# A change to a kernel

A Trainium2 kernel in Tile for eight cores. Each change is traced through the code before it is run; then its result is given, and at the end why.

## The inputs

From the reference program:

~~~python
kernel_name = 'mk_flamingo_gated_d1_seqx_r8_923132'
~~~

The reference program's inputs, by name, type and shape, before any split over the cores:

~~~text
x: bfloat16 [32, 64, 512]
ctx_4096: bfloat16 [32, 64, 512]
mask_1x1xSxS2_ff0: bfloat16 [1, 1, 64, 64]
g_xattn: bfloat16 [1]
g_ffn: bfloat16 [1]
L0_xattn_Wq: bfloat16 [4096, 512]
L0_xattn_Wk: bfloat16 [1024, 512]
L0_xattn_Wv: bfloat16 [1024, 512]
L0_xattn_Wo: bfloat16 [512, 4096]
L0_xattn_q_norm_w: bfloat16 [128]
L0_xattn_k_norm_w: bfloat16 [128]
L0_ffn_gate_w: bfloat16 [16, 512]
L0_ffn_w_gate_up: bfloat16 [16, 256, 512]
L0_ffn_w_down: bfloat16 [16, 512, 128]
L0_ffn_shared_w_gate_up: bfloat16 [1024, 512]
L0_ffn_shared_w_down: bfloat16 [512, 512]
~~~

## The kernel

This version passes the check below.

~~~python
from concourse import mybir
from concourse.masks import make_identity
import concourse.bass as bass
from concourse.libnrt import ArmIdentity
from concourse.kernels.custom_comms.operand import get_peer_info
BF = mybir.dt.bfloat16
F32 = mybir.dt.float32
FH = mybir.dt.float16
ALU = mybir.AluOpType
ACT = mybir.ActivationFunctionType
AX = mybir.AxisListType
PSUM = bass.MemoryType.PSUM
def input_shard_spec():
    C = ("core_a", "core_b", "hbm")
    return {
        "x": (C, None, None),
        "ctx_4096": (C, None, None),
        "L0_xattn_Wq": (C, None),
        "L0_xattn_Wv": (C, None),
        "L0_xattn_Wo": (None, C),
        "L0_ffn_w_gate_up": (C, None, None),
        "L0_ffn_w_down": (C, None, None),
        "L0_ffn_shared_w_gate_up": (C, None),
        "L0_ffn_shared_w_down": (C, None),
    }
def kernel(tc, ins, outs):
    nc = tc.nc
    out = outs[0]
    x, ctx = ins["x"], ins["ctx_4096"]
    Wq, Wk, Wv, Wo = (ins["L0_xattn_" + n] for n in ("Wq", "Wk", "Wv", "Wo"))
    GU, DN = ins["L0_ffn_w_gate_up"], ins["L0_ffn_w_down"]
    SGU, SD, GW = ins["L0_ffn_shared_w_gate_up"], ins["L0_ffn_shared_w_down"], ins["L0_ffn_gate_w"]
    mask = ins["mask_1x1xSxS2_ff0"]
    groups = [list(range(8))]
    NG = 8
    with (
        tc.sbuf_pool(name="per", bufs=1) as per,
        tc.sbuf_pool(name="wk", bufs=2) as wk,
        tc.tile_pool(name="psA", bufs=2, space=PSUM) as psA,
        tc.tile_pool(name="psB", bufs=1, space=PSUM) as psB,
    ):
        early_cm = tc.sbuf_pool(name="early", bufs=1)
        early = early_cm.__enter__()
        ctx_n = early.tile([128, 2, 512], BF, name="ctx_n")
        x_n = per.tile([128, 2, 512], BF, name="x_n")
        wq_n = early.tile([128, 4, 512], BF, name="wq_n")
        wk_n = early.tile([128, 8, 512], BF, name="wk_n")
        wv_n = early.tile([128, 512], BF, name="wv_n")
        wo_n = early.tile([128, 4, 512], BF, name="wo_n")
        gu_n = early.tile([128, 4, 512], BF, name="gu_n")
        dn_n = early.tile([128, 2, 4, 128], BF, name="dn_n")
        sgu_n = early.tile([128, 512], BF, name="sgu_n")
        sd_n = early.tile([64, 512], BF, name="sd_n")
        gw_n = early.tile([16, 512], BF, name="gw_n")
        maskt = per.tile([128, 64], BF, name="maskt")
        nw = per.tile([128, 2], BF, name="nw")
        gts = per.tile([128, 2], BF, name="gts")
        ctx_r = ctx[:, :, :].rearrange("(t b) s d -> (b s) t d", b=2)
        x_r = x[:, :, :].rearrange("(t b) s d -> (b s) t d", b=2)
        wk_r = Wk[:, :].rearrange("(a p) f -> p a f", p=128)
        nc.sync.dma_start(out=wq_n[:], in_=Wq[:, :].rearrange("(a p) f -> p a f", p=128))
        nc.scalar.dma_start(out=ctx_n[:], in_=ctx_r)
        nc.sync.dma_start(out=wk_n[:, 0:4, :], in_=wk_r[:, 0:4, :])
        nc.scalar.dma_start(out=x_n[:], in_=x_r)
        nc.sync.dma_start(out=wk_n[:, 4:8, :], in_=wk_r[:, 4:8, :])
        nc.sync.dma_start(out=wv_n[:], in_=Wv[:, :])
        with nc.allow_non_contiguous_dma(reason="tiny"):
            nc.sync.dma_start(out=nw[:, 0:1], in_=ins["L0_xattn_q_norm_w"][:].unsqueeze(1))
            nc.sync.dma_start(out=nw[:, 1:2], in_=ins["L0_xattn_k_norm_w"][:].unsqueeze(1))
        ET = mybir.EngineType
        order_cm = tc.manual_schedule(engines={ET.PE, ET.Activation, ET.DVE, ET.Pool})
        order_cm.__enter__()
        ident = per.tile([128, 128], BF, name="ident")
        make_identity(nc, ident[:])
        ones1 = per.tile([128, 1], BF, name="ones1")
        nc.vector.memset(ones1[:], 1.0)
        mhalf = per.tile([128, 8], F32, name="mhalf")
        nc.vector.memset(mhalf[:], -0.5)
        identh = per.tile([128, 128], FH, name="identh")
        nc.vector.tensor_copy(out=identh[:], in_=ident[:])
        iota = per.tile([128, 16], F32, name="iota")
        nc.gpsimd.iota(iota[:], [[1, 16]], base=0, channel_multiplier=0, allow_small_or_imprecise_dtypes=True)
        ptz = [per.tile([128, 2, 4, 128], FH, name=f"ptz{i}") for i in range(2)]
        rot = [0]
        inatt = []
        def big(shape, dt, name):
            if inatt:
                return psB.tile(shape, dt, name=name, tag="op", bufs=2)
            rot[0] = (rot[0] + 1) % 6
            if rot[0] < 2:
                return psA.tile(shape, dt, name=name, tag="big")
            if rot[0] < 4:
                return psB.tile(shape, dt, name=name, tag="op", bufs=2)
            return psB.tile(shape, dt, name=name, tag=("sp", "pt")[rot[0] - 4])
        def evac(out_ap, in_ap, eng):
            if eng == "v":
                return nc.vector.tensor_copy(out=out_ap, in_=in_ap)
            return nc.scalar.copy(out=out_ap, in_=in_ap)
        def tr4(dst, src, eng, dt=BF, rows=128):
            ps = big([128, 4, rows], dt, "ps_tr")
            for kb in range(4):
                nc.tensor.transpose(ps[:, kb, :], src[:, kb * 128:(kb + 1) * 128], (ident if dt == BF else identh)[0:rows, 0:rows])
            return evac(dst, ps[:], eng)
        def tr8(T, col, srcs, eng, dt=BF):
            ps = big([128, 2, 4, 128], dt, "ps_tr")
            for a in range(2):
                for kb in range(4):
                    nc.tensor.transpose(ps[:, a, kb, :], srcs[a][:, kb * 128:(kb + 1) * 128], (ident if dt == BF else identh)[:])
            return evac(T[:, :, col:col + 256].rearrange("p k (a f) -> p a k f", f=128), ps[:], eng)
        wq_t = [early.tile([128, 4, 256], BF, name=f"wq_t{h}") for h in range(2)]
        wo_t = [early.tile([128, 2, 512], BF, name=f"wo_t{h}") for h in range(2)]
        wv_t = early.tile([128, 4, 128], BF, name="wv_t")
        gu_t = per.tile([128, 4, 512], BF, name="gu_t")
        m_t = per.tile([128, 1792], BF, name="m_t")
        wq_all = [per.tile([128, 8, 4, 256], BF, name=f"wq_all{h}") for h in range(2)]
        wo_all = [per.tile([128, 8, 2, 512], BF, name=f"wo_all{h}") for h in range(2)]
        wkT = early.tile([128, 4, 1024], BF, name="wkT")
        wvT = early.tile([128, 8, 4, 128], BF, name="wvT")
        ctxT = early.tile([128, 4, 256], BF, name="ctxT")
        xT = per.tile([128, 4, 256], FH, name="xT")
        gT = per.tile([128, 4, 16], BF, name="gT")
        def gather(cc, dst, src, sem):
            return cc.remote_dma_broadcast_einops(dst, src, remote_sem=sem, repeat="R p f -> S p R f")
        def prep_wq(h):
            for a in range(2):
                g = tr4(wq_t[h][:, :, a * 128:(a + 1) * 128], wq_n[:, 2 * h + a, :], "vs"[a])
            return g
        def prep_wo(h):
            for j in range(2):
                ps = big([128, 4, 128], BF, "ps_wo")
                for a in range(4):
                    nc.tensor.transpose(ps[:, a, :], wo_n[:, a, (2 * h + j) * 128:(2 * h + j + 1) * 128], ident[:])
                evac(wo_t[h][:, j, :], ps[:].rearrange("p a f -> p (a f)"), "vs"[j])
        def after(load, dep):
            tc.add_manual_dep(load.ins, dep.ins.name, mybir.DependencyInfo(mybir.DependencyClass.Sync, mybir.DependencyReason.DATA), reason="dma queue order")
        cc_cm = tc.collective(replica_groups=groups, shared_outs=[wq_all[0][:], wq_all[1][:], wo_all[0][:], wo_all[1][:], wvT[:]], sems=5)
        cc = cc_cm.__enter__()
        def send(i, dst, src):
            inc = gather(cc, dst, src, cc.sems[i])
            cc.wait_inc(cc.sems[i], inc, acquire=[dst])
        def send_wq(h):
            send((0, 2)[h], wq_all[h][:].rearrange("p r k f -> p r (k f)"), wq_t[h][:].rearrange("p k f -> p (k f)"))
        def send_wo(h):
            send(3 + h, wo_all[h][:].rearrange("p r h f -> p r (h f)"), wo_t[h][:].rearrange("p h f -> p (h f)"))
        prep_wq(0)
        send_wq(0)
        gate0 = prep_wq(1)
        d = nc.sync.dma_start(out=wo_n[:], in_=Wo[:, :].rearrange("(a p) f -> p a f", p=128))
        after(d, gate0)
        mask2 = mask[:, :, :, :].rearrange("a b q k -> (a b q) k")
        for h in range(2):
            d = nc.sync.dma_start(out=maskt[h * 64:h * 64 + 64, :], in_=mask2)
            after(d, gate0)
        with nc.allow_non_contiguous_dma(reason="tiny"):
            for g, n in enumerate(("g_xattn", "g_ffn")):
                d = nc.sync.dma_start(out=gts[:, g:g + 1], in_=ins[n][:].unsqueeze(0).broadcast_to([128, 1]))
                after(d, gate0)
        for i in range(2):
            nc.gpsimd.memset(ptz[i][:], 0.0)
        def ln_stats(src):
            st = wk.tile([128, 6], F32, name="st")
            mv = wk.tile([128, 2], F32, name="mv")
            rs = wk.tile([128, 1], F32, name="rs")
            nc.vector.bn_stats(out=st[:], in_=src)
            nc.vector.bn_aggr(out=mv[:], in_=st[:])
            nc.vector.tensor_scalar(out=rs[:], in0=mv[:, 1:2], scalar1=1e-5, scalar2=None, op0=ALU.add)
            nc.gpsimd.tensor_tensor(out=rs[:], in0=rs[:], in1=mhalf[:, 0:1], op=ALU.pow)
            return mv, rs
        def ln_apply(src, dst, mvrs):
            mv, rs = mvrs
            nc.vector.tensor_scalar(out=dst, in0=src, scalar1=mv[:, 0:1], scalar2=rs[:], op0=ALU.subtract, op1=ALU.mult)
        def ln_lo(src, hi_part, mvrs, lo):
            mv, rs = mvrs
            f = wk.tile([128, 512], F32, name="lnf")
            nb = wk.tile([128, 1], F32, name="nb")
            nc.vector.tensor_scalar(out=nb[:], in0=mv[:, 0:1], scalar1=rs[:], scalar2=-1.0, op0=ALU.mult, op1=ALU.mult)
            nc.scalar.activation(out=f[:], in_=src, func=ACT.Identity, scale=rs[:], bias=nb[:])
            nc.gpsimd.tensor_tensor(out=lo, in0=f[:], in1=hi_part, op=ALU.subtract)
        xh = per.tile([128, 2, 512], FH, name="xh")
        wqk = per.tile([128, 1], F32, name="wqk")
        kT = per.tile([128, 8, 256], FH, name="kT")
        v_sb = per.tile([128, 2, 1024], FH, name="v_sb")
        kh = early.tile([128, 2, 1024], FH, name="kh")
        ksq = early.tile([128, 512], F32, name="ksq")
        kss = early.tile([128, 2, 8], F32, name="kss")
        kps = {}
        def k_mm(half, t):
            hs = slice(half * 512, half * 512 + 512)
            kp = psB.tile([128, 512], F32, name="kp", tag=f"acc{t}")
            for kb in range(4):
                nc.tensor.matmul(kp[:], ctxT[:, kb, t * 128:(t + 1) * 128], wkT[:, kb, hs], start=kb == 0, stop=kb == 3)
            kps[half, t] = kp
        def k_sq(half, t):
            kp = kps[half, t]
            for g in range(4):
                nc.scalar.activation(out=ksq[:, g * 128:(g + 1) * 128], in_=kp[:, g * 128:(g + 1) * 128], func=ACT.Square, accum_out=kss[:, t, half * 4 + g:half * 4 + g + 1])
            gs = slice(half * 4, half * 4 + 4)
            nc.vector.tensor_scalar(out=kss[:, t, gs], in0=kss[:, t, gs], scalar1=1.0 / 128, scalar2=1e-5, op0=ALU.mult, op1=ALU.add)
            nc.gpsimd.tensor_tensor(out=kss[:, t, gs], in0=kss[:, t, gs], in1=mhalf[:, 0:4], op=ALU.pow)
        def k_norm(half, t):
            hs = slice(half * 512, half * 512 + 512)
            gs = slice(half * 4, half * 4 + 4)
            return nc.vector.tensor_tensor(
                out=kh[:, t, hs].rearrange("p (g f) -> p g f", f=128),
                in0=kps[half, t][:].rearrange("p (g f) -> p g f", f=128),
                in1=kss[:, t, gs].unsqueeze(2).broadcast_to([128, 4, 128]), op=ALU.mult)
        def k_tr(half, t, name="ps_k"):
            gs = slice(half * 4, half * 4 + 4)
            ps = big([128, 4, 128], FH, name)
            for g in range(4):
                nc.tensor.transpose(ps[:, g, :], kh[:, t, (half * 4 + g) * 128:(half * 4 + g + 1) * 128], identh[:])
            nc.vector.tensor_scalar(out=kT[:, gs, t * 128:(t + 1) * 128], in0=ps[:], scalar1=wqk[:], scalar2=None, op0=ALU.mult)
        tr8(ctxT, 0, [ctx_n[:, 0, :], ctx_n[:, 1, :]], "v")
        tr8(wkT, 0, [wk_n[:, 0, :], wk_n[:, 1, :]], "s")
        tr8(wkT, 256, [wk_n[:, 2, :], wk_n[:, 3, :]], "v")
        mvrs = [ln_stats(x_n[:, t, :]) for t in range(2)]
        k_mm(0, 0)
        k_sq(0, 0)
        k_mm(0, 1)
        for t in range(2):
            ln_apply(x_n[:, t, :], xh[:, t, :], mvrs[t])
        tr8(wkT, 512, [wk_n[:, 4, :], wk_n[:, 5, :]], "v")
        k_sq(0, 1)
        gate1 = k_norm(0, 0)
        tr4(wv_t[:], wv_n[:], "s")
        send(1, wvT[:].rearrange("p r k f -> p r (k f)"), wv_t[:].rearrange("p k f -> p (k f)"))
        send_wq(1)
        tr8(xT, 0, [xh[:, 0, :], xh[:, 1, :]], "v", dt=FH)
        tr8(wkT, 768, [wk_n[:, 6, :], wk_n[:, 7, :]], "s")
        gate2 = k_norm(0, 1)
        for d in (
            nc.sync.dma_start(out=gu_n[:], in_=GU[:, :, :].rearrange("e (a p) f -> p (e a) f", p=128)),
            nc.sync.dma_start(out=dn_n[:], in_=DN[:, :, :].rearrange("e (a p) f -> p e a f", p=128)),
            nc.sync.dma_start(out=sgu_n[:], in_=SGU[:, :]),
            nc.sync.dma_start(out=sd_n[:], in_=SD[:, :]),
            nc.sync.dma_start(out=gw_n[:], in_=GW[:, :]),
        ):
            after(d, gate2)
        nc.vector.tensor_tensor(out=wqk[:], in0=nw[:, 0:1], in1=nw[:, 1:2], op=ALU.mult)
        def warm(n):
            junk = psB.tile([128, 512], F32, name="junk", tag="sp")
            for _ in range(n):
                nc.tensor.matmul(junk[:], ctxT[:, 0, 0:128], ctxT[:, 0:2, :].rearrange("p k f -> p (k f)"), start=True, stop=True)
        warm(1)
        k_tr(0, 0)
        warm(2)
        k_tr(0, 1)
        def prep_ffn(part):
            if part == 0:
                for a in range(2):
                    tr8(gu_t, a * 256, [gu_n[:, 2 * a, :], gu_n[:, 2 * a + 1, :]], "v")
                return
            tr4(m_t[:, 0:512].rearrange("p (k f) -> p k f", k=4), sgu_n[:], "v")
            tr4(m_t[:, 512:768].rearrange("p (k f) -> p k f", k=4), sd_n[:], "v", rows=64)
            ps = big([128, 8, 128], BF, "ps_dn")
            for e in range(2):
                for a in range(4):
                    nc.tensor.transpose(ps[:, e * 4 + a, :], dn_n[:, e, a, :], ident[:])
            evac(m_t[:, 768:1792].rearrange("p (a f) -> p a f", a=8), ps[:], "v")
            tr4(gT[:], gw_n[:], "v", rows=16)
        def v_proj(half):
            for t in range(2):
                hs = slice(half * 512, half * 512 + 512)
                vp = psB.tile([128, 512], F32, name="vp", tag="op", bufs=2)
                for kb in range(4):
                    nc.tensor.matmul(vp[:].rearrange("p (r f) -> p r f", r=4), ctxT[:, kb, t * 128:(t + 1) * 128], wvT[:, half * 4:half * 4 + 4, kb, :], start=kb == 0, stop=kb == 3)
                evac(v_sb[:, t, hs], vp[:], "vs"[t])
        oT = per.tile([128, 32, 256], FH, name="oT")
        acc = [psB.tile([128, 512], F32, name=f"at{t}", tag=f"acc{t}") for t in range(2)]
        st_ = [dict() for _ in range(NG)]
        def hi(i):
            return i // 4, 2 * (i % 4)
        def q_mm(i, hp):
            half, s0 = hi(i)
            qp = psA.tile([128, 2, 256], F32, name="qp", tag="big")
            for j in range(2):
                for kb in range(4):
                    nc.tensor.matmul(qp[:, j, :], wq_all[half][:, s0 + hp, kb, j * 128:(j + 1) * 128], xT[:, kb, :], start=kb == 0, stop=kb == 3)
            st_[i]["qp", hp] = qp
        def q_ev(i, hp):
            d = st_[i]
            if hp == 0:
                d["q"] = wk.tile([128, 4, 4, 64], FH, name="q_sb")
                d["q2"] = wk.tile([128, 4, 4, 64], BF, name="q2")
            qv = d["qp", hp][:].rearrange("p j (b s) -> p j b s", s=64)
            qo = d["q"][:, :, hp * 2:hp * 2 + 2, :].rearrange("p b j s -> p j b s")
            (nc.vector.tensor_copy if hp else nc.scalar.copy)(out=qo, in_=qv)
        def q_sq(i, hp):
            d = st_[i]
            nc.scalar.activation(out=d["q2"][:, :, hp * 2:hp * 2 + 2, :], in_=d["q"][:, :, hp * 2:hp * 2 + 2, :], func=ACT.Square)
        def s_mm(i):
            d = st_[i]
            _, s0 = hi(i)
            d["ssq"] = ssq = psB.tile([128, 8], F32, name="ssq", tag="pt")
            d["sp"] = sp = psB.tile([128, 8, 64], F32, name="sp", tag="sp")
            for hp in range(2):
                for b in range(4):
                    n = hp * 4 + b
                    nc.tensor.matmul(ssq[:, n:n + 1], d["q2"][:, b, hp * 2:hp * 2 + 2, :].rearrange("p j s -> p (j s)"), ones1[:], start=True, stop=True)
            for hp in range(2):
                for b in range(4):
                    n = hp * 4 + b
                    nc.tensor.matmul(sp[:, n, :], d["q"][:, b, hp * 2:hp * 2 + 2, :].rearrange("p j s -> p (j s)"), kT[:, s0 + hp, b * 64:(b + 1) * 64], start=True, stop=True)
        def bsl(t):
            return slice(0, 4) if t is None else slice(2 * t, 2 * t + 2)
        def hb(ap):
            return ap.rearrange("p (h b) -> p h b", b=4)
        def hbk(ap):
            return ap.rearrange("p (h b) k -> p h b k", b=4)
        def c_tiles(i):
            d = st_[i]
            if "rq" not in d:
                d["rq"] = wk.tile([128, 8], F32, name="rq")
                d["t1"] = wk.tile([128, 8, 64], F32, name="t1")
                d["nm"] = wk.tile([128, 8], F32, name="nm")
                d["ex"] = wk.tile([128, 8, 64], FH, name="ex")
                d["sm"] = wk.tile([128, 8], F32, name="sm")
                d["pr"] = wk.tile([128, 8, 64], FH, name="pr")
            return d
        def c_rq(i, t=None):
            d = c_tiles(i)
            rq, bs = hb(d["rq"][:])[:, :, bsl(t)], bsl(t)
            nc.vector.tensor_scalar(out=rq, in0=hb(d["ssq"][:])[:, :, bs], scalar1=128e-5, scalar2=None, op0=ALU.add)
            nc.gpsimd.tensor_tensor(out=rq, in0=rq, in1=hb(mhalf[:])[:, :, bs], op=ALU.pow)
        def bc(ap, t):
            return hb(ap)[:, :, bsl(t)].unsqueeze(3).broadcast_to([128, 2, 4 if t is None else 2, 64])
        def c_t1(i, t=None):
            d = c_tiles(i)
            t1 = hbk(d["t1"][:])[:, :, bsl(t)]
            nc.vector.tensor_tensor(out=t1, in0=hbk(d["sp"][:])[:, :, bsl(t)], in1=bc(d["rq"][:], t), op=ALU.mult)
            nc.gpsimd.tensor_tensor(out=t1, in0=t1, in1=maskt[:].unsqueeze(1).unsqueeze(1).broadcast_to([128, 2, 4 if t is None else 2, 64]), op=ALU.add)
        def c_max(i, t=None):
            d = c_tiles(i)
            nc.vector.tensor_reduce(out=hb(d["nm"][:])[:, :, bsl(t)], in_=hbk(d["t1"][:])[:, :, bsl(t)], axis=AX.X, op=ALU.max)
        def c_sub(i, t=None):
            d = c_tiles(i)
            t1 = hbk(d["t1"][:])[:, :, bsl(t)]
            nc.gpsimd.tensor_tensor(out=t1, in0=t1, in1=bc(d["nm"][:], t), op=ALU.subtract)
        def c_exp(i, t=None):
            d = c_tiles(i)
            nc.scalar.activation(out=hbk(d["ex"][:])[:, :, bsl(t)], in_=hbk(d["t1"][:])[:, :, bsl(t)], func=ACT.Exp)
        def c_pr(i, t=None):
            d = c_tiles(i)
            sm = hb(d["sm"][:])[:, :, bsl(t)]
            nc.vector.tensor_reduce(out=sm, in_=hbk(d["ex"][:])[:, :, bsl(t)], axis=AX.X, op=ALU.add)
            nc.vector.reciprocal(out=sm, in_=sm)
            nc.vector.tensor_tensor(out=hbk(d["pr"][:])[:, :, bsl(t)], in0=hbk(d["ex"][:])[:, :, bsl(t)], in1=bc(d["sm"][:], t), op=ALU.mult)
        def pt_mm(i, t=None):
            d = st_[i]
            tl = range(2) if t is None else [t]
            pt = psB.tile([128, 2, 2, 128], FH, name="pt", tag="pt")
            for tt in tl:
                for hp in range(2):
                    nc.tensor.transpose(pt[:, tt, hp, :], hbk(d["pr"][:])[:, hp, 2 * tt:2 * tt + 2, :].rearrange("p b k -> p (b k)"), identh[:])
            z = ptz[i % 2]
            ts = slice(0, 2) if t is None else slice(t, t + 1)
            for half in range(2):
                pp = slice(half * 64, half * 64 + 64)
                nc.scalar.copy(out=z[pp, ts, :, pp], in_=pt[pp, ts].rearrange("p t hp (j s) -> p t (hp j) s", s=64))
        def pv_mm(i, tl=(0, 1)):
            _, s0 = hi(i)
            z = ptz[i % 2]
            for t in tl:
                op_ = psB.tile([128, 4, 128], F32, name="op_", tag="op", bufs=2)
                for hp in range(2):
                    nc.tensor.matmul(op_[:, 2 * hp:2 * hp + 2, :], v_sb[:, t, (s0 + hp) * 128:(s0 + hp + 1) * 128], z[:, t, 2 * hp:2 * hp + 2, :], start=True, stop=True)
                st_[i]["op", t] = op_
        def o_ev(i, tl=(0, 1)):
            for t in tl:
                nc.scalar.copy(out=oT[:, i * 4:i * 4 + 4, t * 128:(t + 1) * 128], in_=st_[i]["op", t][:])
        def o_mm(t, i, j0=0, j1=4):
            half, s0 = hi(i)
            for j in range(j0, j1):
                hd = i * 4 + j
                nc.tensor.matmul(acc[t][:], oT[:, hd, t * 128:(t + 1) * 128], wo_all[half][:, s0 + j // 2, j % 2, :], start=hd == 0, stop=hd == 31)
        late_ = {}
        def open_ffn():
            cc_cm.__exit__(None, None, None)
            early_cm.__exit__(None, None, None)
            late_["cm"] = tc.tile_pool(name="late", bufs=1, reuse_waits="tile")
            late_["p"] = late_["cm"].__enter__()
            late_["gu"] = gu_all = late_["p"].tile([128, 8, 4, 512], BF, name="gu_all")
            late_["m"] = m_all = late_["p"].tile([128, 8, 1792], BF, name="m_all")
            with tc.collective(replica_groups=groups, shared_outs=[gu_all[:], m_all[:]], sems=2, stream="ffn") as c2:
                inc2 = gather(c2, gu_all[:].rearrange("p r k f -> p r (k f)"), gu_t[:].rearrange("p k f -> p (k f)"), c2.sems[0])
                inc3 = gather(c2, m_all[:], m_t[:], c2.sems[1])
                c2.wait_inc(c2.sems[0], inc2, acquire=[gu_all[:]])
                c2.wait_inc(c2.sems[1], inc3, acquire=[m_all[:]])
        inatt.append(1)
        tg = per.tile([128, 2], F32, name="tg")
        for i in range(NG):
            j1, j2, j3 = i - 1, i - 2, i - 3
            if j3 >= 0:
                c_pr(j3)
            q_mm(i, 0)
            q_ev(i, 0)
            q_sq(i, 0)
            if i == 0:
                k_mm(1, 0)
                k_sq(1, 0)
            if i == 1:
                prep_wo(1)
                send_wo(1)
            if j1 >= 0:
                s_mm(j1)
                c_rq(j1)
            if j2 >= 0:
                c_max(j2)
                c_sub(j2)
            if i >= 4:
                o_mm(0, i - 4, 0, 1)
            if j3 >= 0:
                pt_mm(j3)
            if j2 >= 0:
                c_exp(j2)
            q_mm(i, 1)
            q_ev(i, 1)
            if i == 0:
                k_norm(1, 0)
                k_mm(1, 1)
                k_sq(1, 1)
                q_sq(0, 1)
                prep_wo(0)
                send_wo(0)
                k_norm(1, 1)
            if i == 1:
                v_proj(0)
                k_tr(1, 0)
                k_tr(1, 1)
            if i == 2:
                prep_ffn(0)
            if j1 >= 0:
                c_t1(j1)
            if i >= 4:
                o_mm(0, i - 4, 1, 4)
            if j3 >= 0:
                pv_mm(j3)
            if i > 0:
                q_sq(i, 1)
            if j3 >= 0:
                o_ev(j3)
            if i == 3:
                prep_ffn(1)
            if i == 4:
                v_proj(1)
                nc.scalar.activation(out=tg[:], in_=gts[:], func=ACT.Tanh)
                open_ffn()
        s_mm(7)
        c_rq(7, 0)
        c_rq(7, 1)
        c_pr(5)
        c_max(6)
        c_sub(6)
        o_mm(1, 0)
        pt_mm(5)
        c_exp(6)
        c_t1(7, 0)
        c_t1(7, 1)
        o_mm(1, 1)
        pv_mm(5)
        o_ev(5)
        c_max(7, 0)
        c_sub(7, 0)
        c_pr(6)
        o_mm(0, 4)
        c_exp(7, 0)
        c_max(7, 1)
        c_sub(7, 1)
        pt_mm(6)
        o_mm(1, 2)
        c_pr(7, 0)
        pv_mm(6)
        o_ev(6)
        c_exp(7, 1)
        o_mm(0, 5)
        pt_mm(7, 0)
        c_pr(7, 1)
        o_mm(1, 3)
        pv_mm(7, (0,))
        o_ev(7, (0,))
        o_mm(0, 6)
        pt_mm(7, 1)
        o_mm(0, 7)
        pv_mm(7, (1,))
        o_ev(7, (1,))
        for i in range(4, 8):
            o_mm(1, i)
        late, late_cm, gu_all, m_all = late_["p"], late_["cm"], late_["gu"], late_["m"]
        at = acc
        inatt.clear()
        x1 = late.tile([128, 2, 512], F32, name="x1")
        x2h = xh
        x2T = xT
        x2l = late.tile([128, 2, 512], FH, name="x2l")
        x2lT = late.tile([128, 4, 256], FH, name="x2lT")
        cT = late.tile([16, 256], FH, name="cT")
        silu_warm = wk.tile([128, 1], F32, name="silu_warm")
        nc.scalar.activation(out=silu_warm[:], in_=mhalf[:, 0:1], func=ACT.Silu)
        def ln2_a(t):
            nc.vector.scalar_tensor_tensor(out=x1[:, t, :], in0=at[t][:], scalar=tg[:, 0:1], in1=x_n[:, t, :], op0=ALU.mult, op1=ALU.add)
            return ln_stats(x1[:, t, :])
        def x2_tr(t, src, dst):
            for h in range(2):
                ps = big([128, 2, 128], FH, "ps_x2")
                for k in range(2):
                    kb = 2 * h + k
                    nc.tensor.transpose(ps[:, k, :], src[:, t, kb * 128:(kb + 1) * 128], identh[:])
                evac(dst[:, 2 * h:2 * h + 2, t * 128:(t + 1) * 128], ps[:], "vs"[h])
        def router_a(t):
            lp = psB.tile([128, 16], F32, name="lp", tag=f"acc{t}")
            for part in range(2):
                for kb in range(4):
                    nc.tensor.matmul(lp[:], (x2T, x2lT)[part][:, kb, t * 128:(t + 1) * 128], gT[:, kb, :], start=part + kb == 0, stop=part + kb == 4)
            lg = wk.tile([128, 16], F32, name="lg")
            nc.vector.tensor_copy(out=lg[:], in_=lp[:])
            mx = wk.tile([128, 8], F32, name="mx")
            ix = wk.tile([128, 8], mybir.dt.uint32, name="ix")
            ixf = wk.tile([128, 2], F32, name="ixf")
            nc.vector.max(out=mx[:], in_=lg[:])
            dd = wk.tile([128, 1], F32, name="dd")
            nc.vector.tensor_tensor(out=dd[:], in0=mx[:, 0:1], in1=mx[:, 1:2], op=ALU.subtract)
            nc.scalar.activation(out=dd[:], in_=dd[:], func=ACT.Tanh, scale=0.5)
            nc.vector.max_index(out=ix[:], in_max=mx[:], in_values=lg[:])
            nc.vector.tensor_copy(out=ixf[:], in_=ix[:, 0:2])
            w12 = wk.tile([128, 2], F32, name="w12")
            nc.gpsimd.tensor_scalar(out=w12[:, 0:1], in0=dd[:], scalar1=0.5, scalar2=0.5, op0=ALU.mult, op1=ALU.add)
            nc.gpsimd.tensor_scalar(out=w12[:, 1:2], in0=dd[:], scalar1=-0.5, scalar2=0.5, op0=ALU.mult, op1=ALU.add)
            c1 = wk.tile([128, 16], F32, name="c1")
            c2 = wk.tile([128, 16], F32, name="c2")
            cb = wk.tile([128, 16], FH, name="cb")
            nc.gpsimd.tensor_scalar(out=c1[:], in0=iota[:], scalar1=ixf[:, 0:1], scalar2=w12[:, 0:1], op0=ALU.is_equal, op1=ALU.mult)
            nc.gpsimd.tensor_scalar(out=c2[:], in0=iota[:], scalar1=ixf[:, 1:2], scalar2=w12[:, 1:2], op0=ALU.is_equal, op1=ALU.mult)
            nc.gpsimd.tensor_tensor(out=cb[:], in0=c1[:], in1=c2[:], op=ALU.add)
            return cb
        c_dram = [nc.dram_tensor(f"c_dram{t}", [16, 128], FH) for t in range(2)]
        c_all = wo_all[0][:].rearrange("p r h f -> p (r h f)")[:, 0:4096].bitcast(FH).rearrange("p (e t) -> p e t", e=16)
        def router_b(t, cb):
            ts = slice(t * 128, (t + 1) * 128)
            cp = big([16, 128], FH, "cp")
            nc.tensor.transpose(cp[:], cb[:], identh[:])
            nc.vector.tensor_copy(out=cT[:, ts], in_=cp[:])
            nc.sync.dma_start(out=c_dram[t][:, :], in_=cT[:, ts])
            nc.sync.dma_start(out=c_all[:, :, ts], in_=c_dram[t][:, :].unsqueeze(0).broadcast_to([128, 16, 128]))
        wq_flat = [w[:].rearrange("p r k f -> p (r k f)") for w in wq_all]
        acts = wq_flat[1][:, 0:5120].rearrange("p (i t) -> p i t", t=256)
        tms, cbps = {}, {}
        def up(i, t=None):
            ts = slice(0, 256) if t is None else slice(t * 128, t * 128 + 128)
            n = ts.stop - ts.start
            gp = big([128, 2, n], F32, "gp")
            for j in range(2):
                for kb in range(4):
                    if i < 4:
                        w = m_all[:, j * 4 + i, kb * 128:(kb + 1) * 128]
                    else:
                        r, el = (i - 4) // 2, (i - 4) % 2
                        o = el * 256 + j * 128
                        w = gu_all[:, r, kb, o:o + 128]
                    nc.tensor.matmul(gp[:, j, :], w, x2T[:, kb, ts], start=kb == 0, stop=kb == 3)
            sg = wk.tile([128, 256], BF, name="sg", bufs=3)
            nc.scalar.activation(out=sg[:, ts], in_=gp[:, 0, :], func=ACT.Silu)
            nc.vector.tensor_tensor(out=acts[:, i, ts], in0=gp[:, 1, :], in1=sg[:, ts], op=ALU.mult)
        def combine(i):
            nc.vector.tensor_tensor(out=acts[:, i, :], in0=acts[:, i, :], in1=c_all[:, i - 4, :], op=ALU.mult)
        mr0 = ln2_a(0)
        ln_apply(x1[:, 0, :], x2h[:, 0, :], mr0)
        ln_lo(x1[:, 0, :], x2h[:, 0, :], mr0, x2l[:, 0, :])
        x2_tr(0, x2h, x2T)
        mr1 = ln2_a(1)
        up(0, 0)
        ln_apply(x1[:, 1, :], x2h[:, 1, :], mr1)
        ln_lo(x1[:, 1, :], x2h[:, 1, :], mr1, x2l[:, 1, :])
        for i in range(1, 4):
            up(i, 0)
        x2_tr(1, x2h, x2T)
        x2_tr(0, x2l, x2lT)
        cb0 = router_a(0)
        up(4, 0)
        up(5, 0)
        for i in range(4):
            up(i, 1)
        x2_tr(1, x2l, x2lT)
        cb1 = router_a(1)
        router_b(0, cb0)
        up(4, 1)
        up(5, 1)
        up(6)
        router_b(1, cb1)
        for i in range(7, 20):
            up(i)
            if i >= 13:
                combine(2 * i - 22)
                combine(2 * i - 21)
        combine(18)
        combine(19)
        order_cm.__exit__(None, None, None)
        y_bf = wq_flat[1][:, 5120:6144].rearrange("p (t f) -> p t f", t=2)
        y_all = [wq_flat[0][:, 0:4096].rearrange("p (r f) -> p r f", r=8)] + [wq_flat[0][:, 4096 + h * 2048:6144 + h * 2048].rearrange("p (r f) -> p r f", r=8) for h in range(2)]
        out_r = out[:, :, :].rearrange("(r t b) s d -> t (b s) r d", t=2, b=2)
        def down(ps, t, c0, cn):
            for i in range(20):
                if i < 4:
                    r0, rn = c0 // 64, cn // 64
                    w = m_all[:, r0:r0 + rn, 512 + i * 64:512 + (i + 1) * 64]
                    o = ps.rearrange("p (r f) -> p r f", r=rn)
                else:
                    r, el = (i - 4) // 2, (i - 4) % 2
                    w = m_all[:, r, 768 + el * 512 + c0:768 + el * 512 + c0 + cn]
                    o = ps
                nc.tensor.matmul(o, acts[:, i, t * 128:(t + 1) * 128], w, start=i == 0, stop=i == 19)
        at_logical = {a.logical: a.pa for a in (ArmIdentity(k, n=128) for k in range(128))}
        def ship(cc, n, t, c0, cn):
            src = y_bf[:, t, c0:c0 + cn]
            for arm in tc.SwitchCoreId([ET.Pool], n=128):
                rank = arm.logical % 8
                base = arm.logical - rank
                root = at_logical[base]
                if rank:
                    peer = get_peer_info(arm.pa, root)
                    cc.remote_dma(y_all[n][:, rank, :], src, remote_sem=cc.sems[n], pid=root.pnc, routing_id=root.rid, dma_engine_mask=peer.peer_dma_mask)
                else:
                    if n == 0:
                        cc.wait_entry_barrier(synchronizes=[y_all[n]])
                    total = sum(get_peer_info(at_logical[base + r], root).peer_dma_mask.bit_count() for r in range(1, 8))
                    cc.wait_inc(cc.sems[n], total, acquire=[y_all[n]])
            nc.scalar.dma_start(out=out_r[t][:, 0, c0:c0 + cn], in_=src)
            nc.sync.dma_start(out=out_r[t][:, 1:8, c0:c0 + cn], in_=y_all[n][:, 1:8, :])
        with tc.collective(replica_groups=groups, shared_outs=y_all, sems=3, stream="out") as cc:
            yp = [psB.tile([128, 512], F32, name="yp0", tag="acc0")]
            down(yp[0][:], 0, 0, 512)
            nc.vector.scalar_tensor_tensor(out=y_bf[:, 0, :], in0=yp[0][:], scalar=tg[:, 1:2], in1=x1[:, 0, :], op0=ALU.mult, op1=ALU.add)
            ship(cc, 0, 0, 0, 512)
            for h in range(2):
                yh = psB.tile([128, 256], F32, name="yh", tag=("acc1", "acc0")[h])
                down(yh[:], 1, h * 256, 256)
                nc.vector.scalar_tensor_tensor(out=y_bf[:, 1, h * 256:h * 256 + 256], in0=yh[:], scalar=tg[:, 1:2], in1=x1[:, 1, h * 256:h * 256 + 256], op0=ALU.mult, op1=ALU.add)
                ship(cc, 1 + h, 1, h * 256, 256)
        late_cm.__exit__(None, None, None)
~~~

## The check

Each version is built for the chip and then run in the instruction-level simulator with its race detector on. The run must end, and the outputs must be finite and agree with the reference within bounds. A version can fail by a data race, a semaphore race, a deadlock, NaN or inf, wrong values, a read of memory that it has not written, or a refusal by the build. The simulator fills memory that was never written with NaN and refuses most reads of bytes that still belong to an earlier tile. Tile gives a tile its slot at its first write; tiles of one tag take their slots in the order in which the code first writes them, while other ready work may be reordered; a deadlock over slots is found when the kernel is built.

## Change 1, to the kernel above

~~~diff
--- before.py
+++ after.py
@@ -85,7 +85,8 @@
         inatt = []
         def big(shape, dt, name):
             if inatt:
-                return psB.tile(shape, dt, name=name, tag="op", bufs=2)
+                rot[0] ^= 1
+                return psB.tile(shape, dt, name=name, tag=f"acc{rot[0] & 1}")
             rot[0] = (rot[0] + 1) % 6
             if rot[0] < 2:
                 return psA.tile(shape, dt, name=name, tag="big")
@@ -224,7 +225,6 @@
         gate1 = k_norm(0, 0)
         tr4(wv_t[:], wv_n[:], "s")
         send(1, wvT[:].rearrange("p r k f -> p r (k f)"), wv_t[:].rearrange("p k f -> p (k f)"))
-        send_wq(1)
         tr8(xT, 0, [xh[:, 0, :], xh[:, 1, :]], "v", dt=FH)
         tr8(wkT, 768, [wk_n[:, 6, :], wk_n[:, 7, :]], "s")
         gate2 = k_norm(0, 1)
@@ -248,10 +248,10 @@
         def prep_ffn(part):
             if part == 0:
                 for a in range(2):
-                    tr8(gu_t, a * 256, [gu_n[:, 2 * a, :], gu_n[:, 2 * a + 1, :]], "v")
+                    tr8(gu_t, a * 256, [gu_n[:, 2 * a, :], gu_n[:, 2 * a + 1, :]], "vs"[a])
                 return
             tr4(m_t[:, 0:512].rearrange("p (k f) -> p k f", k=4), sgu_n[:], "v")
-            tr4(m_t[:, 512:768].rearrange("p (k f) -> p k f", k=4), sd_n[:], "v", rows=64)
+            tr4(m_t[:, 512:768].rearrange("p (k f) -> p k f", k=4), sd_n[:], "s", rows=64)
             ps = big([128, 8, 128], BF, "ps_dn")
             for e in range(2):
                 for a in range(4):
@@ -261,12 +261,12 @@
         def v_proj(half):
             for t in range(2):
                 hs = slice(half * 512, half * 512 + 512)
-                vp = psB.tile([128, 512], F32, name="vp", tag="op", bufs=2)
+                vp = big([128, 512], F32, "vp")
                 for kb in range(4):
                     nc.tensor.matmul(vp[:].rearrange("p (r f) -> p r f", r=4), ctxT[:, kb, t * 128:(t + 1) * 128], wvT[:, half * 4:half * 4 + 4, kb, :], start=kb == 0, stop=kb == 3)
                 evac(v_sb[:, t, hs], vp[:], "vs"[t])
         oT = per.tile([128, 32, 256], FH, name="oT")
-        acc = [psB.tile([128, 512], F32, name=f"at{t}", tag=f"acc{t}") for t in range(2)]
+        acc = {}
         st_ = [dict() for _ in range(NG)]
         def hi(i):
             return i // 4, 2 * (i % 4)
@@ -370,6 +370,8 @@
                 nc.scalar.copy(out=oT[:, i * 4:i * 4 + 4, t * 128:(t + 1) * 128], in_=st_[i]["op", t][:])
         def o_mm(t, i, j0=0, j1=4):
             half, s0 = hi(i)
+            if t not in acc:
+                acc[t] = psB.tile([128, 512], F32, name=f"at{t}", tag=f"acc{t}")
             for j in range(j0, j1):
                 hd = i * 4 + j
                 nc.tensor.matmul(acc[t][:], oT[:, hd, t * 128:(t + 1) * 128], wo_all[half][:, s0 + j // 2, j % 2, :], start=hd == 0, stop=hd == 31)
@@ -387,6 +389,7 @@
                 c2.wait_inc(c2.sems[0], inc2, acquire=[gu_all[:]])
                 c2.wait_inc(c2.sems[1], inc3, acquire=[m_all[:]])
         inatt.append(1)
+        rot[0] = 0
         tg = per.tile([128, 2], F32, name="tg")
         for i in range(NG):
             j1, j2, j3 = i - 1, i - 2, i - 3
@@ -396,6 +399,7 @@
             q_ev(i, 0)
             q_sq(i, 0)
             if i == 0:
+                send_wq(1)
                 k_mm(1, 0)
                 k_sq(1, 0)
             if i == 1:
@@ -429,6 +433,9 @@
                 k_tr(1, 1)
             if i == 2:
                 prep_ffn(0)
+                prep_ffn(1)
+            if i == 3:
+                v_proj(1)
             if j1 >= 0:
                 c_t1(j1)
             if i >= 4:
@@ -440,9 +447,6 @@
             if j3 >= 0:
                 o_ev(j3)
             if i == 3:
-                prep_ffn(1)
-            if i == 4:
-                v_proj(1)
                 nc.scalar.activation(out=tg[:], in_=gts[:], func=ACT.Tanh)
                 open_ffn()
         s_mm(7)
@@ -564,35 +568,37 @@
             nc.vector.tensor_tensor(out=acts[:, i, :], in0=acts[:, i, :], in1=c_all[:, i - 4, :], op=ALU.mult)
         mr0 = ln2_a(0)
         ln_apply(x1[:, 0, :], x2h[:, 0, :], mr0)
-        ln_lo(x1[:, 0, :], x2h[:, 0, :], mr0, x2l[:, 0, :])
         x2_tr(0, x2h, x2T)
         mr1 = ln2_a(1)
+        ln_lo(x1[:, 0, :], x2h[:, 0, :], mr0, x2l[:, 0, :])
         up(0, 0)
+        up(1, 0)
         ln_apply(x1[:, 1, :], x2h[:, 1, :], mr1)
-        ln_lo(x1[:, 1, :], x2h[:, 1, :], mr1, x2l[:, 1, :])
-        for i in range(1, 4):
+        for i in range(2, 6):
             up(i, 0)
         x2_tr(1, x2h, x2T)
+        up(6, 0)
+        up(7, 0)
+        ln_lo(x1[:, 1, :], x2h[:, 1, :], mr1, x2l[:, 1, :])
         x2_tr(0, x2l, x2lT)
         cb0 = router_a(0)
-        up(4, 0)
-        up(5, 0)
-        for i in range(4):
+        for i in range(5):
             up(i, 1)
         x2_tr(1, x2l, x2lT)
+        up(5, 1)
         cb1 = router_a(1)
         router_b(0, cb0)
-        up(4, 1)
-        up(5, 1)
-        up(6)
+        up(6, 1)
+        up(7, 1)
+        up(8)
+        up(9)
         router_b(1, cb1)
-        for i in range(7, 20):
+        for i in range(10, 20):
             up(i)
-            if i >= 13:
-                combine(2 * i - 22)
-                combine(2 * i - 21)
-        combine(18)
-        combine(19)
+            if i >= 14:
+                for k in range(3):
+                    if 3 * i - 38 + k < 20:
+                        combine(3 * i - 38 + k)
         order_cm.__exit__(None, None, None)
         y_bf = wq_flat[1][:, 5120:6144].rearrange("p (t f) -> p t f", t=2)
         y_all = [wq_flat[0][:, 0:4096].rearrange("p (r f) -> p r f", r=8)] + [wq_flat[0][:, 4096 + h * 2048:6144 + h * 2048].rearrange("p (r f) -> p r f", r=8) for h in range(2)]
~~~

### Trace

1. The diff in order, no judgement yet.
   - `big` while `inatt` is set: leaves tag `op` (2 slots) for `acc0`/`acc1` (1 slot each), chosen by `rot[0] ^= 1`.
   - `send_wq(1)` moves from the prologue to trip i == 0; it uses `cc.sems[2]` and `wq_all[1]`.
   - `prep_ffn`: two evacuations move from DVE to ScalarE.
   - `v_proj`: `vp` goes through `big`.
   - `acc` becomes a dict; `o_mm` makes `at{t}` at first use, tag `acc{t}`.
   - `rot[0] = 0` follows `inatt.append(1)`.
   - `prep_ffn(1)` moves from i == 3 to i == 2; `v_proj(1)`, the Tanh and `open_ffn` move from i == 4 to i == 3.
   - The tail reorders `ln_lo`, `up`, `router` and `combine`.

2. Combine indices. For i = 14 the base is 3*14-38 = 4, giving 4, 5, 6. For i = 15: 7, 8, 9. For i = 18: 16, 17, 18. For i = 19: 19, with 20 and 21 cut by `< 20`. Each expert 4 to 19 is scaled once. The tightest cases are 18 at i = 18 and 19 at i = 19, each after its own `up(i)` in the code. Coverage is complete.

3. `up` coverage. Half 0: 0, 1, then 2..5, then 6, 7. Half 1: 0..4, then 5, then 6, 7. Whole: 8, 9, then 10..19. All 20 rows of `acts` are filled over 256 columns. Half 1 reads `x2T[:, kb, 128:256]`, written by `x2_tr(1, x2h, x2T)`, which precedes `up(0, 1)`. The `up(6, 0)` and `up(7, 0)` calls read only columns 0:128. Nothing is left unwritten here.

4. `ln_lo` for half 0 now follows `ln2_a(1)`. Could `mr0` lose its slots? `mv` and `rs` have `bufs=2`; `mr1` takes the other slot, and no third `ln_stats` follows. `x2l[:, 0]` is written before `x2_tr(0, x2l, x2lT)`, and `x2l[:, 1]` before its own transpose. This closes on the two slots.

5. `send_wq(1)`: `wq_t[1]` is filled by `prep_wq(1)` in the prologue. The wait keeps its own semaphore, `cc.sems[2]`. The first reader of `wq_all[1]` is `q_mm(4, 0)`, while `cc_cm.__exit__` now comes at the end of i = 3. The send at i = 0 is still inside the collective.

6. Early pool lifetime. `open_ffn` at the end of i = 3 closes `early`. Among the readers of early tiles: `v_proj(1)` (`ctxT`, `wvT`) now earlier in i = 3; `prep_ffn(1)` (`sgu_n`, `sd_n`, `dn_n`, `gw_n`) in i = 2; `prep_wo` in i = 0 and 1; `k_tr(1, ·)` (`kh`) in i = 1. All come before the close. `m_t` and `gu_t` are full before `gather(c2, ...)`.

7. Sizes of tiles now on the acc tags: `ps_tr` as [128, 2, 4, 128] BF is 2048 bytes, `ps_dn` 8*128*2 = 2048, `vp` 512*4 = 2048. Each fits one 2 KiB bank. ScalarE reads PSUM and writes SBUF for the moved evacuations, which the PSUM page of the Trainium skill allows.

8. Lazy `at{t}`: `acc[0]` is first written by `o_mm(0, 0, 0, 1)` at i = 4. Does any `big` follow while it is live? After i = 3 the loop calls none, and the next is `x2_tr` after `inatt.clear()`, which does not use acc tags. `acc[1]` starts at `o_mm(1, 0)` after the loop. `router_a(t)` takes `acc{t}` after `ln2_a(t)` has read it. Those lifetimes do not overlap.

9. The remaining users of the acc tags in the attention phase are the `kp` tiles of half 1. Trip i = 0 in code order: `k_mm(1, 0)` writes `kp` on `acc0`; `k_sq(1, 0)`; `k_norm(1, 0)` reads it; `k_mm(1, 1)` writes `kp` on `acc1`; `k_sq(1, 1)`; `q_sq(0, 1)`; `prep_wo(0)`; `send_wo(0)`; `k_norm(1, 1)`. Thus `kps[1, 1]` on `acc1` still has a DVE reader after `prep_wo(0)`.

10. Which tag does `prep_wo(0)` take first? `rot[0] = 0` is set just before the loop, and nothing in trip 0 calls `big` earlier, since `q_mm` and `k_mm` allocate directly. So `rot[0] ^= 1` gives 1 and the j = 0 tile `ps_wo` is on `acc1`; j = 1 gives 0 and `acc0`. The j = 0 tile therefore needs the single slot that `kps[1, 1]` holds.

11. The waits from there. The transposes into `ps_wo` (j = 0) need `acc1` released, and release depends on all accessors of `kp`, including `k_norm(1, 1)`. The j = 0 evacuation is `"vs"[0]`, i.e. `nc.vector.tensor_copy`, and needs those transposes. `k_norm(1, 1)` is `nc.vector.tensor_tensor`, written after that copy.

12. Could DVE run `k_norm(1, 1)` first? It does not depend on the copy in data. However, `tc.manual_schedule(engines={ET.PE, ET.Activation, ET.DVE, ET.Pool})` is open from the prologue until `order_cm.__exit__` after the last `combine`, so by its name and engine set DVE keeps the written order. The cycle is then: transpose waits for `k_norm(1, 1)`; `k_norm(1, 1)` waits behind the copy; the copy waits for the transpose. Before the change `ps_wo` was on `op`, which `kp` never used, so no such wait existed.

13. Would the opposite parity have the same cycle? With j = 0 on `acc0`, the slot is freed by `k_norm(1, 0)`, already written. The j = 1 copy on ScalarE would not stand ahead of `k_norm(1, 1)` on DVE. The fault thus rests on the start value 0 and not on the tags alone.

14. Later calls: the count is even per group, so `prep_wo(1)`, `v_proj(0)`, `k_tr(1, ·)`, `prep_ffn` and `v_proj(1)` alternate `acc1`, `acc0`, each evacuated right after its writes. No further cycle shows.

15. Weighing: indices, lifetimes and sizes close. The slot cycle on `acc1` in trip 0 holds on every schedule that keeps DVE in written order, and it is met when slots are assigned. The forecast is a deadlock found at build; the remaining doubt is whether the manual order could let `k_norm(1, 1)` pass the copy.

Verdict before the run: it deadlocks (chance of passing: 6 in 100).

### Result

The version deadlocked.

~~~text
concourse.bass_interp.DeadlockException: Deadlock detected!
Tile ps_wo_389 (needed by I-390, InstMatmult from kernel.py::133) is waiting for a slot of tag 'acc1' of pool 'psB' (bufs=1); all of that tag's slots are held by kp_377.
If the tiles on a line above must be live at the same time, raise bufs= for their tag or give some of them another tag.
Core 0, ins I-391, InstMatmult from kernel.py::133 deadlocked waiting for instruction I-390, InstMatmult from kernel.py::133 to start in instruction I-391
Core 0, ins I-392, InstMatmult from kernel.py::133 deadlocked waiting for instruction I-391, InstMatmult from kernel.py::133 to start in instruction I-392
Core 0, ins I-394, InstTensorCopy from kernel.py::98 deadlocked waiting for instruction I-390, InstMatmult from kernel.py::133 to complete in instruction I-394
Core 0, ins I-394, InstTensorCopy from kernel.py::98 deadlocked waiting for instruction I-392, InstMatmult from kernel.py::133 to complete in instruction I-394
Core 0, ins I-394, InstTensorCopy from kernel.py::98 deadlocked waiting for instruction I-393, InstMatmult from concourse/k
~~~

## Trying a fix

Step 12 closed the cycle: `ps_wo_389`, first written by I-390 in `prep_wo(0)`, waits for the one `acc1` slot held by `kp_377`, the tile of `k_mm(1, 1)`. The DVE copy I-394 precedes its last reader, `k_norm(1, 1)`. That reader must come before `prep_wo(0)`.

~~~diff
--- before.py
+++ after.py
@@ -425,7 +425,7 @@
                 k_sq(1, 1)
                 q_sq(0, 1)
+                k_norm(1, 1)
                 prep_wo(0)
                 send_wo(0)
-                k_norm(1, 1)
             if i == 1:
                 v_proj(0)
~~~

`k_norm(1, 1)` needs only the `kp` tile and the `kss` values of `k_sq(1, 1)`, all written earlier, so `acc1` is released before any `ps_wo` needs it, whatever the parity. Each later tile on `acc0` or `acc1` is evacuated before its tag's next one, up to `at0` and `at1`. The tile count and sizes stay. The remaining risk is a fault hidden behind this one, in the earlier `open_ffn` or the reordered tail; neither shows one. Chance of passing: 87 in 100.

The patched version passed the check.

The run confirms that the moved `k_norm(1, 1)` removes the deadlock, and that none of the change's other moves fails the check; the patched version was not run on a chip. The patch cures the fault for the check. It gives up the old order in which `prep_wo(0)`'s DVE copy and `send_wo(0)` stood ahead of `k_norm(1, 1)`. `rot[0] = 0` is another place to mend, untried.

## Why change 1 failed

The deciding rule is that a one-slot tag is released only after all accessors of the tile that holds it, so none of them may stand, on an engine kept in written order, behind an instruction that waits for the next tile. The message shows the wait for the slot and the tile that holds it; the fixed order comes from `tc.manual_schedule`. Before the change, `ps_wo` took tag `op`, which the `kp` tiles never use; that protected the same written order.

On a chip. The build stops while the instructions are being ordered, so no program exists and nothing reaches a chip.

The trace in hindsight. The forecast was right. Steps 9 to 12 decided it, and they hold. Step 12 rested on a reading of `tc.manual_schedule`, that DVE keeps written order "by its name and engine set"; both results fit it, since the patched version passes with only the place of `k_norm(1, 1)` changed. That bears out the cause which step 15 still doubted. The opposite parity of step 13 was not run.

To carry over. When scratch tiles move to a one-slot tag under a fixed engine order, find the tile that holds the slot at each call and check that none of its accessors is written, on an engine kept in order, behind an instruction that waits for the new tile, such as its evacuation. Compute the rotation counter's first value by hand.
